# A change to a kernel

A Trainium2 kernel in Tile. Each change is traced through the code before it is run; then its result is given, and at the end why.

## The inputs

The reference program's inputs, by name, type and shape:

~~~text
x: float32 [8, 128, 64, 64]
L0_conv_off_w: float32 [27, 128, 3, 3]
L0_conv_off_b: float32 [27]
L0_conv_w: float32 [128, 128, 3, 3]
L0_conv_b: float32 [128]
L0_conv_gamma: float32 [128]
L0_conv_beta: float32 [128]
L1_conv_gate_w: float32 [4, 128]
L1_conv_gate_b: float32 [4]
L1_conv_gate_bias: float32 [4]
L1_conv_expert_w: float32 [4, 128, 128, 3, 3]
L1_conv_expert_b: float32 [4, 128]
L1_conv_shared_w: float32 [128, 128, 3, 3]
L1_conv_shared_b: float32 [128]
~~~

## The kernel

This version passes the check below. Parts that the changes do not touch are left out, as marked.

~~~python
from contextlib import ExitStack
import concourse.bass as bass
import concourse.tile as tile
from concourse import mybir
from concourse._compat import with_exitstack
from concourse.masks import make_identity
F32 = mybir.dt.float32
I32 = mybir.dt.int32
AF = mybir.ActivationFunctionType
ALU = mybir.AluOpType
AX = mybir.AxisListType
PSUM = bass.MemoryType.PSUM
DRAM = bass.MemoryType.DRAM
P = 128
H = W = 64
HW = H * W
HP = WP = H + 2
TAPS = 9
NT = HW // P
CH = 512
NCH = HW // CH
TPC = CH // P
# ... lines 23 to 28 left out
GN_EPS = 1e-5
BN_EPS = 1e-5
REACH = 2
NR = 2 * REACH + 1
T = 4
Q = T + 2 * REACH
HALF = Q * Q
NCOL = 15
NROW = H // T
NB = NROW // 2
GT = 3
NGR = NCOL // GT
M = 3 * T
WB = W + 2
ROWPAD = REACH
NQI = H + 2 * ROWPAD
XSTEP = TAPS * T
# ... lines 46 to 51 stand in the diff
PLANE = 3 * WB
ROW = 3 * PLANE
@with_exitstack
def deform_moe_conv(
    ctx: ExitStack,
# ... lines 57 to 72 left out
):
    nc = tc.nc
    B = x.shape[0]
    const = ctx.enter_context(tc.tile_pool(name="const", bufs=1))
    small = ctx.enter_context(tc.tile_pool(name="small", bufs=2))
    dram = ctx.enter_context(tc.tile_pool(name="dram", bufs=1, space=DRAM))
# ... lines 79 to 89 left out
    nhalf = const.tile([P, 1], F32, name="nhalf")
    nc.gpsimd.memset(nhalf, -0.5)
    db_sb = const.tile([P, 1], F32, name="db_sb")
    gamma_sb = const.tile([P, 1], F32, name="gamma_sb")
    beta_sb = const.tile([P, 1], F32, name="beta_sb")
# ... lines 95 to 103 stand in the diff
        pm = ps_s.tile([P, 4], F32, name="pm", tag="pss")
        nc.tensor.matmul(pm[:, 0:1], lhsT=gsel, rhs=mv[:, 0:1], start=True, stop=True)
        d = small.tile([P, 1], F32, name="d")
        nc.vector.tensor_tensor(d, mv[:, 0:1], pm[:, 0:1], ALU.subtract)
        e = small.tile([P, 1], F32, name="e")
        nc.vector.scalar_tensor_tensor(e, d, d, mv[:, 1:2], ALU.mult, ALU.add)
        pv = ps_s.tile([P, 4], F32, name="pv", tag="pss")
        nc.tensor.matmul(pv[:, 0:1], lhsT=gsel, rhs=e, start=True, stop=True)
        gm = small.tile([P, 1], F32, name="gm")
        nc.vector.tensor_tensor(gm, mv[:, 0:1], d, ALU.subtract)
        if scale is None:
            scale = small.tile([P, 1], F32, name="scale")
            shift = small.tile([P, 1], F32, name="shift")
        rsqrt(scale, pv[:, 0:1], GN_EPS)
        nc.vector.scalar_tensor_tensor(shift, gm, -1.0, scale, ALU.mult, ALU.mult)
        pooled = small.tile([P, 1], F32, name="pooled")
        nc.vector.tensor_tensor(pooled, d, scale, ALU.mult)
        return scale, shift, pooled
# ... lines 122 to 130 left out
    rowwise = [dram.tile([H, 27, W], F32, name=f"rowwise{b}") for b in range(B)]
    colwise = [dram.tile([TAPS, W, H], F32, name=f"colwise{b}") for b in range(B)]
    tables_y, tables_x = (
        [dram.tile([n], F32, name=f"tab{a}{i}") for i in range(2)]
        for a, n in (("y", (H + 2 * REACH) * GROW), ("x", NROW * JROW))
    )
    y_table, x_table = ([t[b % 2] for b in range(B)] for t in (tables_y, tables_x))
    steps = const.tile([P, NR], F32, name="steps")
    for r in range(NR):
        nc.gpsimd.memset(steps[:, r : r + 1], float(REACH - r))
# ... lines 141 to 144 left out
    most = const.tile([P, B], F32, name="most")
    pads = [const.tile([P, NQI, W], F32, name=f"pad{i}") for i in range(2)]
    count_i = const.tile([1, 1], I32, name="count_i")
    def dense():
        with ExitStack() as st:
            st.enter_context(tc.manual_schedule())
            a1 = st.enter_context(tc.tile_pool(name="d1", bufs=1))
# ... lines 152 to 161 stand in the diff
                nc.gpsimd.memset(t[:, ROWPAD + H :], 0.0)
            offw_sb = a1.tile([P, TAPS, 32], F32, name="offw_sb")
            nc.gpsimd.memset(offw_sb[:, :, 27:32], 0.0)
            offu_sb = [a1.tile([P, 3, 32], F32, name=f"offu_sb{i}") for i in range(2)]
            offb_sb = a1.tile([P, 1], F32, name="offb_sb")
# ... lines 167 to 176 left out
            for i, at in ((0, 0), (1, H - 1)):
                for half in (slice(0, W), slice(W, P)):
                    nc.gpsimd.affine_select(
                        out=nudge[half, i : i + 1], in_=nudge[half, i : i + 1],
                        compare_op=ALU.is_equal,
                        fill=0.0, base=-at, pattern=[[0, 1]], channel_multiplier=1,
                    )
            combos = [a1.tile([P, H // 2, W], F32, name=f"combo{i}") for i in range(2)]
            sides = slice(0, W), slice(W, P)
            raw_off = combos[1].rearrange("p h w -> p (h w)")[:, OFF_AT : OFF_AT + 18 * W].rearrange(
                "p (v t n) -> p v t n", v=3, t=2
            )
            space = combos[0].rearrange("p h w -> p (h w)")
            dist, mask = space[:, 0:YSTEP], space[0:W, YSTEP : 2 * YSTEP]
            early_x = space[W:P, 2 * YSTEP : 2 * YSTEP + NR * 2 * EARLY * XSTEP].rearrange(
                "p (i n) -> p i n", i=NR
            )
            x_wts = [a1.tile([P, XROW], F32, name=f"xwts{i}") for i in range(3)]
            y_wts = [a1.tile([P, T, 3, W, 3], F32, name=f"ywts{i}") for i in range(2)]
            for t in y_wts:
                nc.gpsimd.memset(t, 0.0)
            samples = [a1.tile([P, 31, 3, WB], F32, name=f"samples{i}") for i in range(2)]
            dw_sb = a1.tile([P, TAPS, P], F32, name="dw_sb")
            ystats = a1.tile([P, B, NB + 1, 6], F32, name="ystats")
            ymvs = a1.tile([P, B, 2], F32, name="ymvs")
            count_f = a1.tile([1, 1], F32, name="count_f")
# ... lines 203 to 223 stand in the diff
                    for c in range(NCH)
                ]
                for c in range(NCH):
                    nc.vector.bn_stats(stats[:, c, :], part[c])
                    yield from pause(2)
                mv = small.tile([P, 2], F32, name="mv")
                nc.vector.bn_aggr(mv, stats)
                yield from pause(6)
                pm = ps_c.tile([P, CH], F32, name="pm", tag="pc")
                nc.tensor.matmul(pm[:, 0:1], lhsT=gsel, rhs=mv[:, 0:1], start=True, stop=True)
                yield from pause(4)
                d = small.tile([P, 1], F32, name="d")
                nc.vector.tensor_tensor(d, mv[:, 0:1], pm[:, 0:1], ALU.subtract)
                ev = small.tile([P, 1], F32, name="e")
                nc.vector.scalar_tensor_tensor(ev, d, d, mv[:, 1:2], ALU.mult, ALU.add)
                gm = small.tile([P, 1], F32, name="gm")
                nc.vector.tensor_tensor(gm, mv[:, 0:1], d, ALU.subtract)
                yield from pause(3)
# ... lines 242 to 253 stand in the diff
                for c in range(0, NCH, 2):
                    nc.scalar.activation(part[c], part[c], AF.Identity, bias=shift, scale=scale)
                    nc.vector.tensor_scalar(
                        part[c + 1], part[c + 1], scale, shift, ALU.mult, ALU.add
                    )
                    yield from pause(2)
                yield from pause(2)
# ... lines 261 to 264 left out
                even, odd = two[:, :, 0], two[:, :, 1]
                def combine(j):
                    lo, hi, op = (
                        (0, 2, ALU.subtract), (1, 2, ALU.add), (2, 1, ALU.subtract),
                        (1, 3, ALU.subtract),
                    )[j]
                    for half in range(2):
                        rows = [
                            pad[:, ROWPAD - 1 + H // 2 * half + i :][:, 0 : H // 2 : 2]
# ... lines 274 to 276 left out
                        nc.vector.tensor_tensor(
                            combo_of[j][:, half * n : half * n + n], *rows, op
                        )
                        yield from pause(2)
# ... lines 281 to 285 left out
                def tap(j, kx):
                    if kx == 1:
                        pcs[j] = ps_c.tile([P, CH], F32, name="pc", tag="pc")
                    lo, hi = max(0, 1 - kx), min(W, W + 1 - kx)
                    for q in range(4):
                        nc.tensor.matmul(
                            pcs[j][32 * q : 32 * q + 32].rearrange("p (h w) -> p h w", w=W)[
                                :, :, lo:hi
                            ],
                            lhsT=weight_of[j][:, kx],
                            rhs=combo_of[j][:, 8 * q : 8 * q + 8, lo + kx - 1 : hi + kx - 1],
                            start=(kx == 1), stop=(kx == 2),
                            skip_group_check=True,
# ... lines 299 to 335 stand in the diff
                turned = omc.rearrange("p w h -> p h w")
                if b:
                    nc.scalar.copy(turned, by_rows)
                else:
                    nc.scalar.copy(turned[:, 0 : H // 8], by_rows[:, 0 : H // 8])
                    nc.vector.tensor_copy(turned[:, H // 8 :], by_rows[:, H // 8 :])
                yield from pause(4)
                for j in range(4):
                    (nc.sync if b or j % 2 == 0 else nc.scalar).dma_start(
# ... lines 345 to 351 stand in the diff
                nc.vector.tensor_reduce(
                    most[:, b : b + 1], omr, AX.X, ALU.max, apply_absolute_value=True
                )
# ... lines 355 to 361 stand in the diff
                    places = [(slice(lo, hi), slice(lo + 1 - k, hi + 1 - k), k)]
                    if k == 2:
                        places.append((slice(0, 1), slice(0, 1), 0))
                    if k == 0:
                        places.append((slice(H - 1, H), slice(H - 1, H), 2))
# ... lines 367 to 380 stand in the diff
                    return bass.AP(
                        tensor=one.tensor, offset=one.offset - 1,
                        ap=[list(one.ap[0])] + [step[d] for d in dims],
                    )
                by_y, by_mask = (
                    t.rearrange("p (v j u) -> p v j u", v=3, u=3) for t in (dist[sides[0]], mask)
                )
                by_x = dist[sides[1]].rearrange("p (j u v) -> p j u v", v=3, u=3)
                for i in range(2):
                    nc.vector.tensor_scalar(
# ... lines 391 to 396 stand in the diff
                yield from pause(2)
                def tent(one, d, i, parts):
                    nc.scalar.activation(one, d, AF.Abs, bias=steps[parts, i : i + 1])
# ... lines 400 to 413 stand in the diff
                    (by_mask[:, :, W - 1, 2], raw_off[sides[0], :, 1, W - 1]),
                ):
# ... lines 416 to 429 stand in the diff
                        for c in range(2):
                            q = first + c + i - REACH - left
                            if 0 <= q < Q:
                                yield first + c, q, slot + c
                def to_table(engine, first, step, part):
                    engine.dma_start(
                        out=bass.AP(
                            tensor=x_table[b].tensor,
                            offset=x_table[b].offset + first,
                            ap=[[step, part.shape[0]], [JROW, part.shape[1]], [1, XSTEP]],
                        ),
                        in_=part,
                    )
                def store_x(i, j0, engines):
                    by_rows = work[W:P, i, j0 * XSTEP :].rearrange("p (j k) -> p j k", k=XSTEP)
                    parts = [
                        (slice(2 + c, W - 2, T), c + i, c, T * XSTEP) for c in range(T)
                    ]
                    pairs = {}
                    for w, q, slot in edges(i):
                        pairs.setdefault(w // T, []).append((w, q, slot))
# ... lines 451 to 458 left out
                def store_early(j0, engines):
                    def block(rows, tents, j):
                        return early_x[rows, tents, j * XSTEP : (j + 1) * XSTEP]
                    k = 0
                    for j in range(j0, j0 + 2):
                        at = x_table[b].offset + j * JROW
                        for c in range(T):
                            engines[k % len(engines)].dma_start(
                                out=bass.AP(
                                    tensor=x_table[b].tensor,
                                    offset=at + c * XROW + c * XSTEP,
                                    ap=[[T * XSTEP, NCOL], [XROW, NR], [1, XSTEP]],
                                ),
                                in_=block(slice(2 + c, W - 2, T), slice(0, NR), j),
                            )
                            k += 1
                        for w in (0, 1, W - 2, W - 1):
                            mine = [
                                (i, q, slot) for i in range(NR) for v, q, slot in edges(i)
                                if v == w
                            ]
                            i, q, slot = mine[0]
                            engines[k % len(engines)].dma_start(
                                out=bass.AP(
                                    tensor=x_table[b].tensor,
                                    offset=at + q * XROW + slot * XSTEP,
                                    ap=[[0, 1], [XROW, len(mine)], [1, XSTEP]],
                                ),
                                in_=block(slice(w, w + 1), slice(i, i + len(mine)), j),
                            )
                            k += 1
                def masked(i):
                    nc.vector.tensor_tensor(work[0:W, i], work[0:W, i], mask, ALU.mult)
                if b:
                    for i in range(NR):
                        yield from tent(work[:, i], dist, i, slice(0, P))
# ... lines 495 to 512 stand in the diff
                    load_y(1, k, nc.gpsimd)
                for i in range(NR):
                    store_x(i, 2 * EARLY, (nc.sync,))
            def load_y(g, k, engine):
                if g >= len(bands):
                    return
                b, j = bands[g]
                h, r = divmod(k, T)
                at = HALF * h + r * Q
                engine.dma_start(
                    out=y_wts[g % 2][at : at + NR * Q, r].rearrange("p a b c -> p (a b c)"),
                    in_=bass.AP(
                        tensor=y_table[b].tensor,
                        offset=y_table[b].offset + (2 * T * j + k) * GROW + (NR - 1) * YSTEP,
                        ap=[[GROW - YSTEP, NR], [0, Q], [1, YSTEP]],
                    ),
                )
            def load_x(g, engine, parts=((0, (NCOL + 1) * T),)):
                if g >= len(bands):
                    return
                b, j = bands[g]
                for slot, n in parts:
                    for h in range(2):
                        engine.dma_start(
                            out=x_wts[g % 3][
                                HALF * h : HALF * h + HALF, slot * XSTEP : (slot + n) * XSTEP
                            ],
                            in_=bass.AP(
                                tensor=x_table[b].tensor,
                                offset=x_table[b].offset + (2 * j + h) * JROW + slot * XSTEP,
                                ap=[[0, Q], [XROW, Q], [1, n * XSTEP]],
                            ),
                        )
            def pick(g):
                b, j = bands[g]
                for h in range(2):
                    one = pads[b % 2][:, 2 * T * j + T * h : 2 * T * j + T * h + 1, 0:1]
                    nc.vector.tensor_copy(
                        picked[g % 2][:, :, h],
                        bass.AP(
                            tensor=one.tensor, offset=one.offset,
                            ap=[list(one.ap[0]), [T, NCOL], [W, Q], [1, Q]],
                        ),
                    )
            def pixels(g):
# ... lines 558 to 564 stand in the diff
                            picked[g % 2][:, c0 + c].rearrange("p h y x -> p (h y x)"),
# ... lines 566 to 572 stand in the diff
            def weights(n):
                if n >= len(bands) * NGR:
                    return
                g, q = divmod(n, NGR)
                s = a6.tile([P, M, 3 * (GT * T + 2)], F32, name="s")
                by_x = x_wts[g % 3].rearrange("p (c m x) -> p m c x", m=M, x=3)
                by_y = y_wts[g % 2].rearrange("p r y w x -> p (r y) w x")
                main = GT * T * q
                parts = [(2 * (q == 0), main, 2 + main, GT * T)]
                if q == 0:
                    parts.append((0, NCOL * T, 0, 2))
                if q == NGR - 1:
                    parts.append((GT * T, NCOL * T + 2, W - 2, 2))
                for at, c, w, k in parts:
                    nc.vector.tensor_tensor(
                        s[:, :, 3 * at : 3 * (at + k)].rearrange("p m (c x) -> p m c x", x=3),
                        by_x[:, :, c : c + k], by_y[:, :, w : w + k], ALU.mult,
                    )
                ss[n] = s
            def sample(n):
                g, q = divmod(n, NGR)
                s, wide = ss.pop(n), 3 * width(q)
                pq = ps_q.tile([P, 2, CH], F32, name="pq")
                by_m = pq[:, :, 0 : M * wide].rearrange("p h (m k) -> p h m k", m=M)
                at = 0
                for c in range(GT * q, GT * q + GT):
                    k = 3 * (T + 2 * (c in (0, NCOL - 1)))
                    for h in range(2):
                        rows = slice(HALF * h, HALF * h + HALF)
                        nc.tensor.matmul(
                            by_m[:, h, :, at : at + k],
                            lhsT=xts[g][rows, c],
                            rhs=s[rows, :, at : at + k],
                            start=True, stop=True,
                        )
                    at += k
                t = samples[g % 2]
                one = t[:, 6:7, 0, 0:1]
                first = 0 if q == 0 else 2 + GT * T * q
                nc.scalar.copy(
                    bass.AP(
                        tensor=one.tensor, offset=one.offset + first,
                        ap=[
                            list(one.ap[0]), [M * PLANE, 2], [PLANE, M], [WB + 1, 3],
                            [1, width(q)],
                        ],
                    ),
                    by_m.rearrange("p h m (a x) -> p h m x a", x=3),
                )
                by_h = t[:, 6:30].rearrange("p (h m) x w -> p h m x w", h=2)
                if q == 0:
                    nc.vector.tensor_copy(by_h[:, :, :, 2, 1], by_m[..., 0])
                if q == NGR - 1:
                    nc.vector.tensor_copy(by_h[:, :, :, 0, W], by_m[..., wide - 1])
# ... lines 627 to 638 left out
            def conv(g):
                b, j = bands[g]
                o = 2 * T * j - 1
                spans = (
                    [(0, 7)] if j == 0 else [(o, 8)] if j < NB - 1 else [(o, 5), (o + 5, 4)]
                )
                for e, (o, n) in enumerate(spans):
                    py = ps_y.tile([P, CH], F32, name="py")[:, 0 : n * W]
                    for i in range(TAPS):
                        yy, xx = divmod(i, 3)
                        m = 3 * (o + 1 - yy - 2 * T * j + 2) + yy
                        nc.tensor.matmul(
                            py,
                            lhsT=dw_sb[:, 3 * (2 - yy) + 2 - xx],
                            rhs=samples[g % 2][:, m : m + 3 * n - 2 : 3, xx, 1 : W + 1],
                            start=(i == 0), stop=(i == TAPS - 1),
                        )
                        yield
                    y = a3.tile([P, CH], F32, name="y")[:, 0 : n * W]
# ... lines 658 to 667 stand in the diff
            nc.sync.dma_start(out=raw_w.rearrange("p k s t -> p k (s t)"), in_=off_w)
            nc.sync.dma_start(out=raw_b.rearrange("p s t -> p (s t)"), in_=off_b)
            reversed_w = offw_sb[:, :, 0:27].rearrange("p k (s t) -> p k s t", t=TAPS)
            offb_row = raw[0:1, TAPS * 30 : TAPS * 33]
            reversed_b = offb_row.rearrange("p (s t) -> p s t", t=TAPS)
            for k in range(TAPS):
                nc.scalar.copy(reversed_w[:, :, :, k], raw_w[:, :, :, TAPS - 1 - k])
            for k in range(TAPS):
                nc.scalar.copy(reversed_b[:, :, k], raw_b[:, :, TAPS - 1 - k])
# ... lines 677 to 683 left out
            def reach():
                near = a1.tile([P, B], F32, name="near")
                nc.vector.tensor_scalar(near, most, float(REACH), None, ALU.is_lt)
                pn = ps_c.tile([P, CH], F32, name="pn", tag="pc")[:, 0:B]
                nc.tensor.matmul(pn[0:1], lhsT=ones_r, rhs=near, start=True, stop=True)
                nc.vector.tensor_reduce(count_f, pn[0:1], AX.X, ALU.add)
                nc.vector.tensor_copy(count_i, count_f)
            u1, u2 = offu_sb
            nc.gpsimd.tensor_tensor(u2, offw_sb[:, 0:3], offw_sb[:, 6:9], ALU.add)
            nc.gpsimd.tensor_tensor(u1, u2, offw_sb[:, 3:6], ALU.add)
            nc.gpsimd.tensor_tensor(u2, u2, offw_sb[:, 3:6], ALU.subtract)
            for u in offu_sb:
                nc.scalar.activation(u, u, AF.Copy, scale=0.5)
# ... lines 697 to 744 stand in the diff
                    pick(2)
                if g < len(bands):
                    close(g)
                xts.pop(g - 1, None)
                if j == 1 and b:
                    nc.vector.bn_aggr(ymvs[:, b - 1], ystats[:, b - 1])
                if (b, j) == (B - 1, 1):
                    reach()
            nc.vector.bn_aggr(ymvs[:, B - 1], ystats[:, B - 1])
# ... lines 754 to 756 left out
            nc.vector.tensor_reduce(vsum, ymvs[:, :, 1], AX.X, ALU.add)
            nc.vector.bn_aggr(ymv, mstats)
            nc.vector.scalar_tensor_tensor(
                ymv[:, 1:2], vsum, 1.0 / B, ymv[:, 1:2], ALU.mult, ALU.add
            )
    def general():
        with ExitStack() as st:
            a1 = st.enter_context(tc.tile_pool(name="g1", bufs=1))
# ... lines 765 to 768 left out
            ps_s = st.enter_context(tc.tile_pool(name="ps_s", bufs=1, space=PSUM))
            ps_o = st.enter_context(tc.tile_pool(name="ps_o", bufs=1, space=PSUM))
            ps_x = st.enter_context(tc.tile_pool(name="ps_x", bufs=1, space=PSUM))
            ps_t = st.enter_context(tc.tile_pool(name="ps_t", bufs=2, space=PSUM))
# ... lines 773 to 778 left out
            pad = padded(a1, "pad")
# ... lines 780 to 786 left out
            for half in range(2):
                rows = slice(64 * half, 64 * half + 64)
# ... lines 789 to 793 left out
            for half in range(2):
                rows = slice(64 * half, 64 * half + 64)
# ... lines 796 to 818 left out
            def prepare(b, made):
# ... lines 820 to 826 left out
                scale, shift, _ = group_affine(ps_s, stats)
                for c in range(NCH):
                    part = pad[:, 1 + 8 * c : 9 + 8 * c, 1 : W + 1]
# ... lines 830 to 833 left out
                for h in range(2):
                    po = ps_o.tile([P, TH, 27], F32, name="po")
                    for c in range(TH // TPC):
                        pc = ps_o.tile([27, CH], F32, name="pc")
                        r = 8 * (h * (TH // TPC) + c)
                        for k in range(TAPS):
                            ky, kx = divmod(k, 3)
# ... lines 841 to 907 left out
            def sample(b, wts, idx, between):
                for g in range(NCH):
                    py = ps_y.tile([P, CH], F32, name="py")
                    for k in range(TAPS):
                        pt = ps_t.tile([P, TPC, P], F32, name="pt")
                        for j in range(TPC):
                            t = g * TPC + j
                            quad = gp.tile([P, 4 * P], F32, name="quad")
                            nc.gpsimd.indirect_dma_start(
                                out=quad,
                                out_offset=None,
                                in_=tables[b % 2],
                                in_offset=bass.IndirectOffsetOnAxis(ap=idx[:, t, k : k + 1], axis=0),
                            )
                            acc = ap4.tile([P, P], F32, name="acc")
                            nc.scalar.activation(
                                acc, quad[:, 0:P], AF.Copy, scale=wts[:, t, k, 0:1]
                            )
                            for s in range(1, 4):
                                nc.vector.scalar_tensor_tensor(
                                    acc, quad[:, s * P : (s + 1) * P], wts[:, t, k, s : s + 1], acc,
                                    ALU.mult, ALU.add,
                                )
                            nc.tensor.transpose(pt[:, j, :], acc, ident)
                        val = ap4.tile([P, CH], F32, name="val", bufs=2)
                        nc.scalar.copy(val, pt.rearrange("p j c -> p (j c)"))
                        nc.tensor.matmul(
                            py, lhsT=dw_sb[:, k, :], rhs=val, start=(k == 0), stop=(k == TAPS - 1)
                        )
                    y = a2.tile([P, CH], F32, name="yg")
                    nc.scalar.activation(y, py, AF.Identity, bias=db_sb)
                    nc.vector.bn_stats(ystats[:, b * NCH + g, :], y)
                    nc.sync.dma_start(out=ydram[b][:, g * CH : (g + 1) * CH], in_=y)
                    next(between, None)
                    next(between, None)
            made = {}
# ... lines 944 to 951 left out
    def layer1():
# ... lines 953 to 958 left out
        with ExitStack() as st:
            st.enter_context(tc.manual_schedule())
            b1 = st.enter_context(tc.tile_pool(name="b1", bufs=1))
            b2 = st.enter_context(tc.tile_pool(name="b2", bufs=2))
            ps_s = st.enter_context(tc.tile_pool(name="ps_s", bufs=1, space=PSUM))
            ps_m = st.enter_context(tc.tile_pool(name="ps_m", bufs=7, space=PSUM))
            NG = 4
            TR = H // 2 // NG
# ... lines 967 to 983 left out
            def load(b):
# ... lines 985 to 987 left out
                for q in range(4):
                    part = slice(q * HW // 4, (q + 1) * HW // 4)
# ... lines 990 to 1011 left out
            def prepare(b, made):
# ... lines 1013 to 1038 left out
                pv = ps_s.tile([P, 4], F32, name="pv", tag="pss")
                nc.tensor.matmul(pv[:, 0:1], lhsT=gsel, rhs=ev, start=True, stop=True)
                yield
                scale = small.tile([P, 1], F32, name="scale")
# ... lines 1043 to 1098 left out
                def transform(g, which, engine):
                    v, r = vs[g], 2 * TR * g
                    even = pad2[:, r + 2 : r + 2 * TR + 2 : 2]
                    odd = pad2[:, r + 1 : r + 2 * TR + 1 : 2]
# ... lines 1103 to 1119 left out
                for kx in range(3) if b == 0 else (slice(0, 3),):
                    part = wmix[:, :, kx]
# ... lines 1122 to 1147 left out
            made, todo = {}, []
            for _ in prepare(0, made):
                pass
            for b in range(B):
# ... lines 1152 to 1154 left out
                for g in range(NG):
                    yo = b2.tile([P, TR, 2, W], F32, name="yo")
                    part = {}
                    def collect(j, pc, g=g, b=b, yo=yo, part=part, bmix=bmix):
                        if j == 1:
                            part["t"] = b2.tile([P, TR, W], F32, name="t1")
                            nc.scalar.activation(part["t"], pc, AF.Identity, bias=bmix, scale=0.5)
                        elif j == 2:
                            for name, sign in (("s", 0.5), ("d", -0.5)):
                                part[name] = b2.tile([P, TR, W], F32, name=name + "12")
# ... lines 1165 to 1176 left out
                    def product(j, kx, pc):
                        rows = {
# ... lines 1179 to 1181 left out
                        nc.tensor.matmul(
                            pc, lhsT=us[j][:, kx], rhs=vs[g][:, rows, kx : kx + W],
# ... lines 1184 to 1188 left out
                        pcs = {j: ps_m.tile([P, TR, W], F32, name="pc") for j in order}
# ... lines 1190 to 1192 left out
                    for j in order:
                        pc = pcs.get(j)
                        if pc is None:
                            pc = ps_m.tile([P, TR, W], F32, name="pc")
# ... lines 1197 to 1214 left out
def kernel(**inputs):
# ... lines 1216 to 1223 left out
    rows = list(range(0, 18, 2)) + list(range(1, 18, 2)) + list(range(18, 27))
    taps = lambda w: w.reshape(w.shape[0], w.shape[1], 9)
# ... lines 1226 to 1260 left out
~~~

## The check

Each version is built for the chip and then run in the instruction-level simulator with its race detector on. The run must end, and the outputs must be finite and agree with the reference within bounds. A version can fail by a data race, a semaphore race, a deadlock, NaN or inf, wrong values, a read of memory that it has not written, or a refusal by the build. The simulator fills memory that was never written with NaN and refuses most reads of bytes that still belong to an earlier tile. Tile gives a tile its slot at its first write; tiles of one tag take their slots in the order in which the code first writes them, while other ready work may be reordered; a deadlock over slots is found when the kernel is built. The race detector takes semaphore waits and drains, with what follows from them, as order. Queue order serves between TensorE's matmuls and transposes, except in the row-tile case below; on another engine it does not order a compute instruction's write after an earlier compute instruction's read, whatever the distance. It also counts as data races, when nothing orders them, two engines on one PSUM bank and 32-partition quadrant, reads included; two matmuls from different row tiles of one tiling mode into one bank and quadrant; and two Pool instructions in which different Q7 cores both read or both write the same 16 partitions, the cores being counted from each operand's start partition. A wait on an engine's compute instruction covers its earlier compute instructions. Most reads of SBUF or PSUM bytes last written under another tensor's name are refused, padding included.

## Change 1, to the kernel above

~~~diff
--- before.py
+++ after.py
@@ -46,6 +46,7 @@
 YSTEP = TAPS * W
 GROW = NR * YSTEP
 EARLY = 2
+BLOCK = "block"
 OFF_AT = 16
 XROW = (NCOL + 1) * T * XSTEP
 JROW = Q * XROW
@@ -95,9 +96,7 @@
     ydram = [dram.tile([P, HW], F32, name=f"yd{b}") for b in range(B)]
     ymv = const.tile([P, 2], F32, name="ymv")
     def rsqrt(dst, var, eps):
-        ve = small.tile([P, 1], F32, name="ve")
-        nc.vector.tensor_scalar(ve, var, eps, None, ALU.add)
-        nc.gpsimd.tensor_tensor(dst, ve, nhalf, ALU.pow)
+        nc.vector.tensor_scalar(dst, var, eps, -0.5, ALU.add, ALU.pow)
     def group_affine(ps_s, stats, scale=None, shift=None):
         mv = small.tile([P, 2], F32, name="mv")
         nc.vector.bn_aggr(mv, stats)
@@ -152,10 +151,9 @@
             a2 = st.enter_context(tc.tile_pool(name="d2", bufs=2))
             a3 = st.enter_context(tc.tile_pool(name="d3", bufs=2))
             a6 = st.enter_context(tc.tile_pool(name="d6", bufs=4))
-            ps_c = st.enter_context(tc.tile_pool(name="ps_c", bufs=2, space=PSUM))
-            ps_q = st.enter_context(tc.tile_pool(name="ps_q", bufs=2, space=PSUM))
+            ps_c = st.enter_context(tc.tile_pool(name="ps_c", bufs=1, space=PSUM))
+            ps_q = st.enter_context(tc.tile_pool(name="ps_q", bufs=3, space=PSUM))
             ps_y = st.enter_context(tc.tile_pool(name="ps_y", bufs=1, space=PSUM))
-            ps_t = st.enter_context(tc.tile_pool(name="ps_t", bufs=1, space=PSUM))
             picked = [a1.tile([P, NCOL, 2, Q, Q], F32, name=f"picked{i}") for i in range(2)]
             for t in pads:
                 nc.gpsimd.memset(t[:, 0:ROWPAD], 0.0)
@@ -203,21 +201,24 @@
             nc.scalar.activation(count_f, nhalf[0:1], AF.Sigmoid)
             xts, ss = {}, {}
             bands = [(b, j) for b in range(B) for j in range(NB)]
+            def pause(n):
+                for _ in range(n):
+                    yield
+            def load_image(b):
+                if b >= B:
+                    return
+                for q in range(4):
+                    rows = slice(16 * q, 16 * q + 16)
+                    nc.sync.dma_start(
+                        out=pads[b % 2][:, ROWPAD + 16 * q : ROWPAD + 16 * q + 16],
+                        in_=x[b].rearrange("c (h w) -> c h w", w=W)[:, rows],
+                    )
+                    yield from pause(4)
             def tables(b):
-                def pause(n):
-                    for _ in range(n):
-                        yield
                 if b == B:
                     return
                 pad = pads[b % 2]
-                for q in range(4):
-                    rows = slice(16 * q, 16 * q + 16)
-                    nc.sync.dma_start(
-                        out=pad[:, ROWPAD + 16 * q : ROWPAD + 16 * q + 16],
-                        in_=x[b].rearrange("c (h w) -> c h w", w=W)[:, rows],
-                    )
-                    yield from pause(5)
-                yield from pause(3)
+                yield from pause(12)
                 stats = small.tile([P, NCH, 6], F32, name="stats")
                 part = [
                     pad[:, ROWPAD + 8 * c : ROWPAD + 8 * c + 8].rearrange("p h w -> p (h w)")
@@ -242,12 +243,8 @@
                 pv = ps_c.tile([P, CH], F32, name="pv", tag="pc")
                 nc.tensor.matmul(pv[:, 0:1], lhsT=gsel, rhs=ev, start=True, stop=True)
                 yield from pause(4)
-                ve = small.tile([P, 1], F32, name="ve")
-                nc.vector.tensor_scalar(ve, pv[:, 0:1], GN_EPS, None, ALU.add)
-                yield from pause(3)
                 scale = small.tile([P, 1], F32, name="scale")
-                nc.gpsimd.tensor_tensor(scale, ve, nhalf, ALU.pow)
-                yield from pause(4)
+                rsqrt(scale, pv[:, 0:1], GN_EPS)
                 shift = small.tile([P, 1], F32, name="shift")
                 nc.vector.scalar_tensor_tensor(shift, gm, -1.0, scale, ALU.mult, ALU.mult)
                 yield
@@ -299,37 +296,24 @@
                         )
                 def taken(j):
                     return pcs.pop(j).rearrange("p (t w) -> p t w", w=W)
+                def block(j):
+                    yield BLOCK
+                    for kx in (1, 0, 2):
+                        tap(j, kx)
+                    yield from pause(2)
                 for j in (1, 2):
                     yield from combine(j)
-                yield from pause(2)
-                tap(1, 1)
-                tap(1, 0)
-                yield from pause(6)
-                tap(1, 2)
-                tap(2, 1)
-                yield from pause(3)
+                yield from block(1)
                 nc.scalar.activation(even, taken(1), AF.Identity, bias=offb_sb)
                 yield from combine(0)
-                yield
-                tap(2, 0)
-                tap(2, 2)
-                yield from pause(3)
+                yield from block(2)
                 m2 = taken(2)
                 nc.vector.tensor_tensor(odd, even, m2, ALU.subtract)
                 nc.vector.tensor_tensor(even, even, m2, ALU.add)
-                yield
                 yield from combine(3)
-                tap(0, 1)
-                tap(0, 0)
-                yield from pause(6)
-                tap(0, 2)
-                tap(3, 1)
-                yield from pause(3)
+                yield from block(0)
                 nc.vector.tensor_tensor(even, even, taken(0), ALU.add)
-                yield from pause(3)
-                tap(3, 0)
-                tap(3, 2)
-                yield from pause(4)
+                yield from block(3)
                 nc.vector.tensor_tensor(odd, odd, taken(3), ALU.subtract)
                 yield
                 by_rows = omr.rearrange("p (h w) -> p h w", w=W)
@@ -345,7 +329,7 @@
                         out=rowwise[b][H // 4 * j : H // 4 * (j + 1)].rearrange("h s w -> s h w"),
                         in_=omr[32 * j : 32 * j + 27].rearrange("p (h w) -> p h w", w=W),
                     )
-                    nc.gpsimd.dma_start(
+                    (nc.gpsimd if b or j % 2 == 0 else nc.sync).dma_start(
                         out=colwise[b][:, :, H // 4 * j : H // 4 * (j + 1)],
                         in_=omc[32 * j + 9 : 32 * j + 18],
                     )
@@ -355,7 +339,7 @@
                 if b == 0:
                     for g in range(2):
                         pick(g)
-                yield from pause(12)
+                yield from pause(10)
                 by_row = rowwise[b].rearrange("h (t k u) w -> h t k (u w)", t=3, k=3)
                 for k in range(3):
                     lo, hi = max(0, k - 1), min(H, H + k - 1)
@@ -367,14 +351,14 @@
                     for outs, parts, v in places:
                         nc.sync.dma_start(out=raw_off[parts, v], in_=by_row[outs, 0::2, k])
                         parts = slice(W + parts.start, W + parts.stop)
-                        nc.gpsimd.dma_start(
+                        (nc.gpsimd if b or k == 1 else nc.scalar).dma_start(
                             out=raw_off[parts, v, 0].rearrange("p (u h) -> p u h", u=3),
                             in_=colwise[b][k::3].rearrange("s w h -> w s h")[outs],
                         )
                 if b == 0:
                     for _ in pixels(0):
                         pass
-                yield from pause(24)
+                yield from pause(22)
                 def moved(side, t, *dims):
                     one = raw_off[sides[side], 0, t, 0:1]
                     step = {"v": [6 * W, 3], "j": [1, W], "u": [W + 1, 3]}
@@ -391,6 +375,10 @@
                         raw_off[:, 2 * i, 0], raw_off[:, 2 * i, 0], nudge[:, i : i + 1],
                         None, ALU.add,
                     )
+                nc.vector.tensor_copy(by_y, moved(0, 0, "v", "j", "u"))
+                nc.vector.tensor_copy(by_y[:, :, 0, 0], raw_off[sides[0], :, 0, 2 * W])
+                nc.vector.tensor_copy(by_y[:, :, W - 1, 2], raw_off[sides[0], :, 0, W - 1])
+                yield from pause(2)
                 nc.vector.tensor_copy(by_x, moved(1, 0, "j", "u", "v"))
                 nc.vector.tensor_copy(by_x[:, 0, 0], raw_off[sides[1], :, 0, 2 * W])
                 nc.vector.tensor_copy(by_x[:, W - 1, 2], raw_off[sides[1], :, 0, W - 1])
@@ -400,14 +388,14 @@
                     yield
                     nc.scalar.activation(one, one, AF.Relu, bias=1.0, scale=-1.0)
                 if b == 0:
-                    n = 2 * EARLY * XSTEP
                     for i in range(NR):
-                        for _ in tent(early_x[:, i], dist[W:P, 0:n], i, sides[1]):
-                            pass
-                nc.vector.tensor_copy(by_y, moved(0, 0, "v", "j", "u"))
-                nc.vector.tensor_copy(by_y[:, :, 0, 0], raw_off[sides[0], :, 0, 2 * W])
-                nc.vector.tensor_copy(by_y[:, :, W - 1, 2], raw_off[sides[0], :, 0, W - 1])
-                yield from pause(2)
+                        at = REACH - i
+                        d, one = dist[W:P, 0 : 2 * EARLY * XSTEP], early_x[:, i]
+                        nc.vector.tensor_scalar(one, d, -1.0, float(1 - at), ALU.mult, ALU.add)
+                        nc.vector.scalar_tensor_tensor(
+                            one, d, float(1 + at), one, ALU.add, ALU.min
+                        )
+                        nc.vector.tensor_scalar(one, one, 0.0, None, ALU.max)
                 for out_, in_ in (
                     (by_mask, moved(0, 1, "v", "j", "u")),
                     (by_mask[:, :, 0, 0], raw_off[sides[0], :, 1, 2 * W]),
@@ -416,14 +404,14 @@
                     nc.scalar.activation(out_, in_, AF.Sigmoid)
                 yield from pause(2)
                 work = a1.tile([P, NR, YSTEP], F32, name="work", tag="om")
-                def store_y():
+                def store_y(i, n):
                     nc.sync.dma_start(
                         out=bass.AP(
                             tensor=y_table[b].tensor,
-                            offset=y_table[b].offset + (NR - 1) * YSTEP,
-                            ap=[[GROW, H], [GROW - YSTEP, NR], [1, YSTEP]],
+                            offset=y_table[b].offset + i * GROW + (NR - 1 - i) * YSTEP,
+                            ap=[[GROW, H], [GROW - YSTEP, n], [1, YSTEP]],
                         ),
-                        in_=work[sides[0]],
+                        in_=work[sides[0], i : i + n],
                     )
                 def edges(i):
                     for first, slot, left in ((0, NCOL * T, 0), (W - 2, NCOL * T + 2, W - Q)):
@@ -495,18 +483,18 @@
                         yield from pause(4)
                         masked(i)
                         store_x(i, 0, (nc.sync,))
-                        yield from pause(4)
-                    store_y()
+                        yield from pause(2)
+                    store_y(0, NR)
                     return
-                store_early(0, (nc.gpsimd, nc.sync))
+                store_early(0, (nc.gpsimd, nc.gpsimd, nc.sync))
+                load_x(0, nc.gpsimd, ((0, 8 * T), (NCOL * T, 4), (8 * T, 7 * T)))
                 for i in range(NR):
                     for _ in tent(work[:, i], dist, i, slice(0, P)):
                         pass
                     masked(i)
-                load_x(0, nc.gpsimd, ((0, 8 * T), (NCOL * T, 4), (8 * T, 7 * T)))
-                store_y()
+                    store_y(i, 1)
                 for k in range(2 * T):
-                    load_y(0, k, nc.sync)
+                    load_y(0, k, nc.scalar if k % 2 else nc.sync)
                 store_early(2, (nc.gpsimd,))
                 load_x(1, nc.gpsimd)
                 for k in range(2 * T):
@@ -558,7 +546,7 @@
                 xts[g] = a2.tile([P, NCOL, P], F32, name="xt")
                 for c0 in range(0, NCOL, 4):
                     n = min(4, NCOL - c0)
-                    pt = ps_t.tile([P, 4, P], F32, name="pt")
+                    pt = ps_c.tile([P, 4, P], F32, name="pt", tag="pc")
                     for c in range(n):
                         nc.tensor.transpose(
                             pt[:, c],
@@ -566,7 +554,6 @@
                             ident,
                         )
                     nc.scalar.copy(xts[g][:, c0 : c0 + n], pt[:, 0:n])
-                    yield
                     yield
             def width(q):
                 return GT * T + 2 * (q in (0, NGR - 1))
@@ -658,10 +645,10 @@
                     nc.scalar.activation(y, py, AF.Identity, bias=db_sb)
                     nc.vector.bn_stats(ystats[:, b, j + e, :], y)
                     nc.sync.dma_start(out=ydram[b][:, o * W : (o + n) * W], in_=y)
-            LOADS = 17
+            STATS = 30
             made, later = tables(0), tables(1)
-            for _ in range(LOADS):
-                next(made)
+            for _ in load_image(0):
+                pass
             raw = combos[0].rearrange("p h w -> p (h w)")
             raw_w = raw[:, 0 : TAPS * 27].rearrange("p (k s t) -> p k s t", s=3, t=TAPS)
             raw_b = raw[0:1, TAPS * 27 : TAPS * 27 + 27].rearrange("p (s t) -> p s t", t=TAPS)
@@ -697,48 +684,57 @@
             nc.sync.dma_start(out=dw_sb, in_=dw)
             for t, src in ((db_sb, db), (gamma_sb, gamma), (beta_sb, beta)):
                 nc.sync.dma_start(out=t, in_=src)
-            for _ in range(LOADS):
-                next(later)
+            for _ in load_image(1):
+                pass
             for _ in made:
                 pass
+            for _ in range(STATS):
+                next(later)
             AHEAD = 3
             for n in range(AHEAD):
                 weights(n)
             made = later
-            CHUNKS = (2, 2, 1)
+            loads, asked = iter(()), False
+            PIXELS, BLOCKS = (0, 1, 5, 6), (3, 8)
+            def tick():
+                nonlocal asked
+                next(loads, None)
+                if not asked:
+                    asked = next(made, None) == BLOCK
             for g in range(len(bands) + 1):
                 b, j = bands[g] if g < len(bands) else (B, 0)
                 if j == NB - 2:
                     for _ in made:
                         pass
+                    asked = False
                     made = tables(b + 2) if b + 2 < B else iter(())
                 turned = pixels(g + 1) if g + 1 < len(bands) else iter(())
+                for q in range(NGR):
+                    if g < len(bands):
+                        weights(g * NGR + q + AHEAD)
+                        sample(g * NGR + q)
+                        if q == 0:
+                            load_x(g + 2, nc.gpsimd)
+                        if q in (2, 3):
+                            for k in range(T * (q - 2), T * (q - 1)):
+                                load_y(g + 2, k, nc.gpsimd)
+                    tick()
                 taps = conv(g - 1) if g else iter(())
-                calls = 0 if g == 0 else 2 * TAPS if bands[g - 1][1] == NB - 1 else TAPS
-                done = q = 0
-                for part, groups in enumerate(CHUNKS):
-                    for _ in range(groups):
-                        if g < len(bands):
-                            weights(g * NGR + q + AHEAD)
-                            sample(g * NGR + q)
-                            if q == 0:
-                                load_x(g + 2, nc.gpsimd)
-                            if q in (2, 3):
-                                for k in range(T * (q - 2), T * (q - 1)):
-                                    load_y(g + 2, k, nc.gpsimd)
-                        q += 1
-                        next(made, None)
-                    while done < calls * (part + 1) // len(CHUNKS):
-                        next(taps)
-                        if calls == TAPS or done % 2 == 0:
-                            next(turned, None)
-                        done += 1
-                        for _ in range((2 if calls <= TAPS else 1) + (done % 2 or g < NB)):
-                            next(made, None)
-                        if done == calls // 2 and g + 2 < len(bands):
+                twice = 2 if g and bands[g - 1][1] == NB - 1 else 1
+                for done, _ in enumerate(taps):
+                    part, odd = divmod(done, twice)
+                    if odd == 0 and part in PIXELS:
+                        next(turned, None)
+                    if odd == 0 and part in BLOCKS and asked:
+                        asked = False
+                        tick()
+                    for _ in range((2 if twice == 1 else 1) + (done % 2 or g < NB)):
+                        tick()
+                    if odd == 0 and part == 4:
+                        if g + 2 < len(bands):
                             pick(g + 2)
-                for _ in taps:
-                    pass
+                        if j == NB - 3:
+                            loads = load_image(b + 2)
                 for _ in turned:
                     pass
                 if g == 0:
~~~

### Trace

1. Inventory, in the diff's order.
 - `BLOCK = "block"`: a marker only.
 - `rsqrt`: one VectorE instruction (add, then pow) replaces VectorE plus Pool; tile `ve` goes.
 - Pools: `ps_c` 2 to 1 buffers, `ps_q` 2 to 3, `ps_t` removed.
 - `load_image` is split out of `tables`, which now opens with `pause(12)`.
 - `tables` calls `rsqrt(scale, pv[:, 0:1], GN_EPS)` and loses seven yields.
 - `block(j)` groups the three taps of one `pcs[j]`.
 - Some DMAs of `colwise` and `raw_off` change issuing engine; two pauses shrink.
 - `by_y` copies move ahead of `by_x`; the early tents go to VectorE.
 - `store_y(i, n)`, and the order of the early stores and loads.
 - `pixels`: `pt` now comes from `ps_c` under tag "pc", with one yield per chunk.
 - Driver: `STATS`, `tick`, `PIXELS`, `BLOCKS`, image loads through `loads`.

2. `rsqrt`. In `tables` the source is `pv[:, 0:1]`, fp32 PSUM, a single tensor input. The Trainium skill (PSUM) allows VectorE to read PSUM with at most one tensor input from there. The value is a variance plus 1e-5, so its power -0.5 is finite. `dst` is written whole. `nhalf` still exists for the Sigmoid call. Nothing fails here.

3. PSUM space. `pq` is `[P, 2, CH]` fp32, 4096 bytes or two banks. New total: 1 + 3*2 + 1 = 8 banks; old total: 2 + 2*2 + 1 + 1 = 8. `pt` is 4*128*4 = 2048 bytes, one bank. It fits exactly.

4. Early tents. With `at = REACH - i`, the first line gives 1 - at - d, the second min(1 + at + d, that), the third max with 0. That equals relu(1 - |d + at|), and `steps` holds REACH - r. `early_x` spans columns 1152 to 1152 + 5*4*36 = 1872, below 2048, on partitions 64 to 127; `mask` is on 0 to 63. Values and bytes agree.

5. `store_y(i, 1)`. The old address of tent i, row h, is h*GROW + (NR-1)*YSTEP + i*(GROW-YSTEP). The new offset, i*GROW + (NR-1-i)*YSTEP, is the same. Five calls cover all five tents before `load_y(0, k, ...)`. For x, `store_early(0, ...)` covers blocks 0 and 1, which `load_x(0, ...)` reads. `load_x(1, ...)` still follows `store_early(2, ...)`.

6. Image loads. Does `load_image(b + 2)` overwrite `pads[b % 2]` too soon? It is set at j = NB-3 = 5, after `pick(g + 2)` has picked band 7 of image b. Four loads sit at ticks 1, 5, 9, 13. From part 4 of g = 5 there are 5*3 = 15 ticks left, so all loads are traced before `tables(b + 2)` starts at j = 6. The order is right.

7. The one "pc" slot with `block`. Could a `pt` be written between the taps of `pcs[j]` and their reader? At `part == 3` the extra `tick()` emits the taps and the first yield. For `twice == 1`, done = 3 gives three more ticks, and the second of them emits the reader. For `twice == 2`, done = 6 gives one tick and done = 7 two, so the reader comes at done = 7, before part 5 at done = 10. At part 8 the same happens within done = 8, or 16 and 17, before `for _ in turned`. The taps are protected.

8. Are `pm` and `pv`, also under "pc", protected? No BLOCK marker precedes them. Yields of `tables`: `pause(12)` gives 1 to 12; eight `bn_stats` with `pause(2)` give 13 to 28; `pause(6)` gives 29 to 34. The 35th `next` emits the `pm` matmul; after `pause(4)` the 39th emits its readers, `d` and then `gm`. The 42nd emits `pv`, and the 46th its reader.

9. First band. `for _ in range(STATS): next(later)` leaves the generator at yield 30. At g = 0, `made = later`, `loads` is empty and `asked` is False. The five `tick()` calls for q = 0..4 are nexts 31 to 35. At q = 4 the matmul `nc.tensor.matmul(pm[:, 0:1], ...)` is emitted and `pm` holds the only "pc" slot. `taps = conv(g - 1) if g else iter(())` is empty, so no tick follows. Then `for _ in turned: pass` runs all of `pixels(1)`, whose first transpose is the first write of a new "pc" tile. At that point `d` has not been emitted.

10. Where does `d` come? At g = 1: q = 0 is next 36, q = 1 is 37, q = 2 is 38, q = 3 is 39. So the reader of `pm` follows `weights` and `sample` for q = 0 to 3 of band 1 in code order.

11. Can VectorE reach `d` while the transposes wait? `sample(5)` multiplies `lhsT=xts[g][rows, c]` with g = 1, filled by `nc.scalar.copy(xts[g][:, c0 : c0 + n], pt[:, 0:n])`. For q = 0 VectorE then has `nc.vector.tensor_copy(by_h[:, :, :, 2, 1], by_m[..., 0])`, which needs those matmuls and stands before `d`. `weights(9)` is a second link: pool `d6` has four buffers, `s` of 5 to 8 are live, and slot 5 is released by `sample(5)`. The cycle is: `pt` waits for `pm`'s release, that waits for `gm` and `d` on VectorE, those stand behind the copy, the copy behind `sample(5)`, and that behind `pt`.

12. Could reordering break it? `d` needs only `mv` and `pm`, so hoisting it over the blocked copy would free the slot. The body is inside `tc.manual_schedule()`, whose name points to code order per engine. The Trainium skill (PSUM) gives VectorE a strict FIFO, so the chip will not hoist. Whether the scheduler might is not printed; that is the remaining doubt. In the code before, `pt` had its own `ps_t` bank, so no such edge existed.

13. Later collisions, if B > 2. At g = 6, 5 + 27 = 32 nexts occur; at g = 7 the five ticks reach 37, so `pm` is live when part 0 writes `pt`. There `d` comes at once, in part 0's ticks, without a VectorE predecessor that needs that `pt`. These cases may only stall, unlike step 9.

14. Weighing. Arithmetic, space, table addresses and taps hold. The certain structural fault is the single "pc" slot: `pm` is taken on the last tick of g = 0, one tick beyond a safe stop, and `pixels(1)` needs that slot before the reader. In code order this is a cycle over slots, met when the kernel is built. The forecast is a deadlock, with a pass only if the scheduler moves `d` forward.

Verdict before the run: it deadlocks (chance of passing: 30 in 100).

### Result

The version deadlocked.

~~~text
DeadlockException: Deadlock detected!
Tile pt_585 (needed by I-586, InstMatmult from kernel.py::551) is waiting for a slot of tag 'pc' of pool 'ps_c' (bufs=1); all of that tag's slots are held by pm_582.
If the tiles on a line above must be live at the same time, raise bufs= for their tag or give some of them another tag.
  line 1253, in kernel: with _tile.TileContext(nc) as tc:
~~~

## Trying a fix

Step 9 found it: pm_582 is the `pm` of `tables(1)`, and pt_585, needed by I-586, the first `pt` of `pixels(1)`; bufs=1 is `ps_c`. Dropping the `pause(4)` behind `pm`, and the same slip behind `pv`, puts each reader before any later "pc" write.

~~~diff
--- before.py
+++ after.py
@@ -233,5 +233,4 @@
                 pm = ps_c.tile([P, CH], F32, name="pm", tag="pc")
                 nc.tensor.matmul(pm[:, 0:1], lhsT=gsel, rhs=mv[:, 0:1], start=True, stop=True)
-                yield from pause(4)
                 d = small.tile([P, 1], F32, name="d")
                 nc.vector.tensor_tensor(d, mv[:, 0:1], pm[:, 0:1], ALU.subtract)
@@ -243,5 +242,4 @@
                 pv = ps_c.tile([P, CH], F32, name="pv", tag="pc")
                 nc.tensor.matmul(pv[:, 0:1], lhsT=gsel, rhs=ev, start=True, stop=True)
-                yield from pause(4)
                 scale = small.tile([P, 1], F32, name="scale")
                 rsqrt(scale, pv[:, 0:1], GN_EPS)
~~~

Matmul and reader now come in one `next`, so no `pt` falls between them at any count. `pm` still comes at the 35th, `pv` at the 38th, and `tables` has eight yields fewer. The taps stay guarded by BLOCK, and PSUM stays at eight banks. The drain at `j == NB - 2` still bounds `tables`. What remains is a race or a second deadlock that the first hid; a pass is likelier. Chance of passing: 77 in 100.

The patched version was refused by the build.

~~~text
DOES NOT COMPILE: (TensorScalarPtr: I-243)Source Kernel "kernel:"File "kernel.py",line 99 [INTERNAL_ERROR] [NCC_IXCG864] ISA check failed
 6# 0x0000556589EDC59B in bin/walrus_driver
[cut]
~~~

### A second try, on top of the first

The deadlock is gone; the first patch held, and a fault it hid now shows. The message is cut at its end, but names I-243, a TensorScalarPtr at `kernel.py` line 99, failing the ISA check. Counted from the hunk that opens `rsqrt`, line 99 is the change's `nc.vector.tensor_scalar(dst, var, eps, -0.5, ALU.add, ALU.pow)`. The version before issued the same add from the same source on VectorE and passed; new there are the second scalar and `ALU.pow`. So the power on VectorE is the likely refusal, which step 2 did not weigh. A repair has to take it off VectorE: the body of `rsqrt` gets back its add into `ve` and Pool's `pow` with `nhalf`. Mending the body serves every caller and keeps the shared call in `tables`.

~~~diff
--- before.py
+++ after.py
@@ -97,5 +97,7 @@
     ymv = const.tile([P, 2], F32, name="ymv")
     def rsqrt(dst, var, eps):
-        nc.vector.tensor_scalar(dst, var, eps, -0.5, ALU.add, ALU.pow)
+        ve = small.tile([P, 1], F32, name="ve")
+        nc.vector.tensor_scalar(ve, var, eps, None, ALU.add)
+        nc.gpsimd.tensor_tensor(dst, ve, nhalf, ALU.pow)
     def group_affine(ps_s, stats, scale=None, shift=None):
         mv = small.tile([P, 2], F32, name="mv")
~~~

Both instructions passed the build in the version before, and Pool reads only SBUF there. `pv` is still read in the same `next` as its matmul, so the "pc" order stands. The new risk is VectorE's `shift` waiting for Pool behind `load_x` and `load_y`; those wait only for uses earlier in the code, so no cycle follows. A race or another refusal further on remains possible, but a pass is likelier. Chance of passing: 82 in 100.

The patched version passed the check.

The run confirms the patched version for this check, not on a chip. It cures both faults. Given up are the one-instruction `rsqrt` and the pauses that let other work stand between `pm` or `pv` and its reader. The `pv` hunk was not tried alone, nor which of `ALU.pow` and the second scalar was refused. The first try's "What remains is a race or a second deadlock" was false: a build refusal followed.

## Why change 1 failed

Two rules decide. The check's own: tiles of one tag are first written in code order, so with one buffer, where `tc.manual_schedule()` keeps code order per engine, a tile's last reader must not stand behind work that needs the tag's next tile. Before the change `pt` had its own `ps_t` bank, and `ps_c` had two buffers.

The build's: each instruction must pass the ISA check. VectorE's add followed by `ALU.pow`, with two immediates, did not; before, VectorE only added and Pool raised to the power. The runs do not separate `ALU.pow` from the pairing.

On a chip. The build stops while the instructions are being ordered, so no program exists and nothing reaches a chip.

The trace in hindsight. The forecast of a deadlock was right; step 9 decided it, with steps 10 and 11 closing the cycle. The trace missed the second fault: step 2 is false in "Nothing fails here", since it weighed PSUM access and values but not whether VectorE takes that instruction.

Step 6 is false in "5*3 = 15 ticks left": `loads` is set after the ticks of part 4, leaving done = 5 to 8, 4*3 = 12 regular ticks. Without an extra BLOCK tick the fourth load comes at g = 6's first tick, still ahead of `next(made)`.

Steps 8 and 11 are false in "its readers, `d` and then `gm`" and "waits for `gm` and `d`": `gm` reads `mv` and `d`, so `d` alone reads `pm`.

Step 12 left reordering open; the result settles that `d` was not moved ahead in this build. Step 13's collisions cannot arise in the patched version, where each of `pm` and `pv` is read in the same `next` that writes it.

To carry over. When tiles are merged into one single-buffer tag and a generator is interleaved with their users, count the `next` calls to each tile's first write and last reader, the first loop trip included, and check that no other tile of the tag is written between them with the reader queued behind its results. When two instructions are fused or moved to another engine, check also that this engine takes the new form.
